# A change to a kernel

A Trainium2 kernel in Tile. Each change is traced through the code before it is run; then its result is given, and at the end why.

## The inputs

From the reference program:

~~~python
kernel_name = 'mk_pixart_resid_d1_seqx_r4_b2ca75'
~~~

The reference program's inputs, by name, type and shape:

~~~text
x: float32 [2, 1024, 256]
cond_1024: float32 [2, 256]
ctx_1024: float32 [2, 77, 256]
L0_xcond_attn1_wq: float32 [256, 1024]
L0_xcond_attn1_wk: float32 [256, 1024]
L0_xcond_attn1_wv: float32 [256, 1024]
L0_xcond_attn1_wo: float32 [1024, 256]
L0_xcond_attn1_bo: float32 [256]
L0_xcond_attn2_wq: float32 [256, 1024]
L0_xcond_attn2_wk: float32 [256, 1024]
L0_xcond_attn2_wv: float32 [256, 1024]
L0_xcond_attn2_wo: float32 [1024, 256]
L0_xcond_attn2_bo: float32 [256]
L0_xcond_ff_w1: float32 [256, 2048]
L0_xcond_ff_b1: float32 [2048]
L0_xcond_ff_w2: float32 [1024, 256]
L0_xcond_ff_b2: float32 [256]
L0_xcond_norm1_w: float32 [256, 512]
L0_xcond_norm1_b: float32 [512]
L0_xcond_norm2_w: float32 [256, 512]
L0_xcond_norm2_b: float32 [512]
L0_xcond_norm3_w: float32 [256, 512]
L0_xcond_norm3_b: float32 [512]
L0_ffn_w1: float32 [1024, 256]
L0_ffn_b1: float32 [1024]
L0_ffn_w2: float32 [256, 1024]
L0_ffn_b2: float32 [256]
~~~

## The kernel

This version passes the check below. Parts that the changes do not touch are left out, as marked.

~~~python
from contextlib import ExitStack
import concourse.bass as bass
import concourse.tile as tile
from concourse import mybir
from concourse.masks import make_identity
from concourse._compat import with_exitstack
FP = mybir.dt.float32
BF = mybir.dt.bfloat16
I32 = mybir.dt.int32
AF = mybir.ActivationFunctionType
ALU = mybir.AluOpType
AX = mybir.AxisListType
ET = mybir.EngineType
P = 128
B, S, D = 2, 1024, 256
CTX = 77
H, DH = 16, 64
NP = H // 2
INNER = H * DH
DFF = 4 * D
F = 1024
NT = B * S // P
TB = S // P
DC = D // P
# ... lines 25 to 28 left out
def block_kernel(ctx: ExitStack, tc: tile.TileContext, a: dict, out: bass.AP):
    nc = tc.nc
    PSUM = bass.MemoryType.PSUM
    def g(name):
        return a["L0_" + name]
    ps2 = ctx.enter_context(tc.tile_pool(name="ps2", bufs=2, space=PSUM))
    def two_banks(name):
        return ps2.tile([P, 1024], FP, tag="s", name=name)
    const = ctx.enter_context(tc.tile_pool(name="const", bufs=1))
    small = ctx.enter_context(tc.tile_pool(name="small", bufs=2))
    hpool = ctx.enter_context(tc.tile_pool(name="hT", bufs=2))
    w8 = ctx.enter_context(tc.tile_pool(name="w8", bufs=2))
    dram = ctx.enter_context(
        tc.tile_pool(name="dram", bufs=1, space=bass.MemoryType.DRAM)
    )
    r_sb = const.tile([P, NT, D], FP, name="r_sb")
# ... lines 45 to 47 left out
    ident_bf = const.tile([P, P], BF, name="ident_bf")
# ... lines 49 to 71 left out
    def normed(dst, src, mv, rstd, i):
        nc.vector.tensor_scalar(
            dst, src, mv[:, i, 0:1], rstd[:, i : i + 1], ALU.subtract, ALU.mult
        )
    class Norm:
        def __init__(self, n, b, xnp, tag="xn"):
            self.n, self.b, self.xnp, self.tag = n, b, xnp, tag
            self.mv = small.tile([P, TB, 2], FP, tag="mv8", name="mv")
            self.r = small.tile([P, TB], FP, tag="r8", name="r8")
            self.nm = small.tile([P, TB], FP, tag="nm8", name="nm8")
            self.xn = {}
        def stats(self, t):
            st = small.tile([P, 6], FP, tag="st6", name="st")
            nc.vector.bn_stats(st, r_sb[:, self.b * TB + t, :])
            nc.vector.bn_aggr(self.mv[:, t, :], st)
        def root(self):
            w = small.tile([P, TB], FP, tag="w8", name="w8")
            nc.vector.tensor_scalar_add(w, self.mv[:, :, 1], EPS)
            newton_rsqrt(self.r, w, TB)
# ... lines 91 to 93 left out
        def root_on_pool(self, lo, n):
            w = small.tile([P, TB], FP, tag="w8", name="w8")[:, :n]
            t = small.tile([P, TB], FP, tag="nr8", name="nr")[:, :n]
# ... lines 97 to 106 left out
        def centred(self, t):
            half = t // 4
            if t % 4 == 0:
                self.xn[half] = self.xnp.tile([P, 4, D], FP, tag=self.tag, name="xn")
            nc.scalar.activation(
                self.xn[half][:, t % 4, :], r_sb[:, self.b * TB + t, :], AF.Identity,
                bias=self.nm[:, t : t + 1], scale=self.r[:, t : t + 1],
            )
        def transposes(self, half, c, bank):
            if half == 0 and c == 0:
                self.hT = hpool.tile([P, DC, S], FP, tag="hT", name=f"h{self.n}T_{self.b}")
            for i in range(4):
                nc.tensor.transpose(
                    bank[:, i * P : (i + 1) * P],
                    self.xn[half][:, i, c * P : (c + 1) * P],
# ... lines 122 to 134 left out
    NU = B * NP * 2
    SLOTS = TB // 2
    LAG = 7
    gu_stack = ExitStack()
    gu = gu_stack.enter_context(tc.tile_pool(name="gu", bufs=2))
    with ExitStack() as sa:
        p1 = sa.enter_context(tc.tile_pool(name="self1", bufs=1))
        p2 = sa.enter_context(tc.tile_pool(name="self2", bufs=2))
        p3 = sa.enter_context(tc.tile_pool(name="self3", bufs=16))
        psx = sa.enter_context(tc.tile_pool(name="psx", bufs=1, space=PSUM))
# ... lines 145 to 147 left out
        qTs, kTs, vs, aTs, pavs, wides, mbs = {}, {}, {}, {}, {}, {}, {}
        POOL_KB = 5
        SQ = 32
        md = [dram.tile([1024], FP, name=f"md{u}") for u in range(NU)]
        td = [dram.tile([2, 1024], FP, name=f"td{u}") for u in range(NU)]
        sT, maccs, paccs, rinvs, tots, few = {}, {}, {}, {}, {}, {}
        wqs, wks, wvs, wos = {}, {}, {}, {}
        def load_pair(n):
            at = n % NP * P
            for held, w in ((wks, "wk"), (wqs, "wq")):
                held[n] = p2.tile([P, DC, P], FP, tag=w, name=w)
                nc.sync.dma_start(
                    out=held[n],
# ... lines 161 to 178 left out
        vec = p1.tile([NV, P], FP, name="vec")
# ... lines 180 to 182 left out
        ctx_sb = w8.tile([CTX, B, D], FP, tag="aT", name="ctx_sb")
# ... lines 184 to 217 left out
        def piece_bank(name):
            return psx.tile([P, 512], FP, tag="f", name=name)
# ... lines 220 to 223 left out
        def project(b, pair, which, half):
            held, w = (qTs, wqs) if which == "q" else (kTs, wks)
            at = (b, pair)
            w = w[b * NP + pair]
            if half == 0:
                pool = w8 if which == "q" else p2
                held[at] = pool.tile([P, S], FP, tag=which + "T", name=which + "T")
            pp = piece_bank("pp")
# ... lines 232 to 236 left out
            o = held[at][:, half * 512 : (half + 1) * 512]
# ... lines 238 to 241 left out
        def values(b, grp, t):
            if t == 0:
                vs[b, grp] = w8.tile([P, TB, 2 * P], FP, tag="v", name="v")
            pp = piece_bank("pv1")
# ... lines 246 to 256 left out
        def back_to_tokens(b, grp, t):
            aT = aTs[b, grp]
            last = (b, grp) == (B - 1, NP // 2 - 1)
            po = two_banks("po_last")[:, :512] if last else piece_bank("po")
# ... lines 261 to 267 left out
                    )
            rv = r_sb[:, b * TB + t : b * TB + t + 2, :]
            due.append(lambda: nc.vector.tensor_tensor(
                rv, po.rearrange("p (t d) -> p t d", d=D), rv, ALU.add
            ))
        def place(u):
            return u // (2 * NP), u // 2 % NP, u % 2
        def scores(u, kb):
            b, pair, qh = place(u)
            sc = two_banks("sc")
            for j in range(2):
                rows = slice(j * DH, (j + 1) * DH)
                nc.tensor.matmul(
                    sc[:, j * 512 : (j + 1) * 512],
                    lhsT=kTs[b, pair][rows, kb * P : (kb + 1) * P],
                    rhs=qTs[b, pair][rows, qh * 512 : (qh + 1) * 512],
                    start=True,
                    stop=True,
                )
            sT[u, kb] = p3.tile([P, 1024], FP, tag="sT", name="sT")
            return sc
        def running_max(u, kb, sc):
            if kb == 1:
                maccs[u] = p1.tile([P, 1024], FP, tag="macc", name="macc")
            if kb:
                old = sT[u, 0] if kb == 1 else maccs[u]
                nc.vector.tensor_tensor(maccs[u], old, sc, ALU.max)
        def max_turned(u):
            wides[u] = p1.tile([P, 1024], FP, tag="wide", name="wide")
            nc.vector.transpose(wides[u], maccs.pop(u))
        def max_folded(u):
            quarters = small.tile([P, 4, SQ], FP, tag="mq", name="mq")
            nc.vector.tensor_reduce(
                quarters[:, 0, :], wides[u].rearrange("p (i k) -> p i k", k=SQ), AX.X, ALU.max
            )
            for i in range(1, 4):
                nc.vector.tensor_reduce(
                    quarters[:SQ, i, :], quarters[i * SQ : (i + 1) * SQ, 0, :].unsqueeze(2),
                    AX.X, ALU.max,
                )
            col = small.tile([SQ, SQ], FP, tag="mcol", name="mcol")
            nc.vector.tensor_reduce(
                col, quarters[:SQ, :, :].rearrange("p i k -> p k i"), AX.X, ALU.max
            )
            row = small.tile([SQ, SQ], FP, tag="mrow", name="mrow")
            nc.vector.transpose(row, col)
            nc.sync.dma_start(out=md[u].rearrange("(p k) -> p k", k=SQ), in_=row)
            nc.sync.dma_start(out=wides[u], in_=md[u].partition_broadcast(P))
# ... lines 316 to 326 stand in the diff
            t = sT[u, kb]
            nc.scalar.activation(t, t, AF.Exp)
            if u == NU - 1:
                return
            if kb == 1:
                paccs[u] = p2.tile([P, 1024], FP, tag="pacc", name="pacc")
            if kb:
                old = sT[u, 0] if kb == 1 else paccs[u]
                nc.gpsimd.tensor_tensor(paccs[u], old, t, ALU.add)
        def times_v(u, kb):
            b, pair, qh = place(u)
            if kb == 0:
                pavs[u] = psx.tile([P, 512], FP, tag="av", name="pav")
            for j in range(2):
                at = pair % 2 * P + j * DH
                nc.tensor.matmul(
                    pavs[u][j * DH : (j + 1) * DH, :],
                    lhsT=vs[b, pair // 2][:, kb, at : at + DH],
                    rhs=sT[u, kb][:, j * 512 : (j + 1) * 512],
                    start=(kb == 0),
                    stop=(kb == TB - 1),
                )
            del sT[u, kb]
        def home(u):
            b, pair, qh = place(u)
            return aTs[b, pair // 2][:, pair % 2, qh * 512 : (qh + 1) * 512]
        def evacuated(u):
            b, pair, qh = place(u)
            if pair % 2 == 0 and qh == 0:
                aTs[b, pair // 2] = w8.tile([P, 2, S], FP, tag="aT", name="aT")
            nc.scalar.copy(home(u), pavs.pop(u))
        def sums_by_ones(tot, src, start, stop):
            for j in range(2):
                nc.tensor.matmul(
                    tot[j * DH : (j + 1) * DH, :512],
                    lhsT=ones[:, :DH],
                    rhs=src[:, j * 512 : (j + 1) * 512],
                    start=start,
                    stop=stop,
                )
        def sums_in_quarters(tot, src):
            for i in range(4):
                nc.tensor.matmul(
                    tot[i * SQ : (i + 1) * SQ, :256],
                    lhsT=ones[:, :SQ],
                    rhs=src[:, i * 256 : (i + 1) * 256],
                    start=True,
                    stop=True,
# ... lines 375 to 387 stand in the diff
                out=td[u][0, :].rearrange("(i n) -> i n", n=256),
                in_=rinvs[u].rearrange("(i k) n -> i k n", k=SQ)[:, 0, :256],
            )
            few[u] = small.tile([P, 8], FP, tag="few", name="few")
            nc.sync.dma_start(out=few[u], in_=td[u][0, :].rearrange("(p i) -> p i", i=8))
        def inverted_packed(u):
            t = few.pop(u)
            nc.vector.reciprocal(t, t)
            nc.sync.dma_start(out=td[u][1, :].rearrange("(p i) -> p i", i=8), in_=t)
            for j in range(2):
                nc.sync.dma_start(
                    out=rinvs[u][j * DH : (j + 1) * DH, :],
                    in_=td[u][1, j * 512 : (j + 1) * 512].partition_broadcast(DH),
                )
        def inverted(u, part):
            at = slice(part * P, (part + 1) * P)
            nc.vector.reciprocal(rinvs[u][:, at], rinvs[u][:, at])
        def normalised(u):
            nc.gpsimd.tensor_tensor(home(u), home(u), rinvs.pop(u), ALU.mult)
        h1T, mvs, rws, xns, pts = {}, {}, {}, {}, {}
        def first_stats(b, half):
            st = small.tile([P, 4, 6], FP, tag="st4", name="st")
            mv = mvs[b, half] = p1.tile([P, 4, 2], FP, tag="mv4", name="mv", bufs=4)
            rw = rws[b, half] = p1.tile([P, 3, 4], FP, tag="rw4", name="rw", bufs=4)
            for i in range(4):
                nc.vector.bn_stats(st[:, i, :], r_sb[:, b * TB + 4 * half + i, :])
                nc.vector.bn_aggr(mv[:, i, :], st[:, i, :])
            nc.vector.tensor_scalar(rw[:, 0, :], mv[:, :, 1], 1.0 + EPS, EPS * EPS, ALU.mult, ALU.add)
            nc.vector.tensor_scalar_add(rw[:, 1, :], mv[:, :, 1], EPS)
        def first_root(b, half):
            first_sqrt(b, half)
            first_inverse(b, half)
        def first_sqrt(b, half):
            rw = rws[b, half]
            nc.scalar.sqrt(rw[:, :2, :], rw[:, :2, :])
        def first_inverse(b, half):
            mv, rw = mvs[b, half], rws[b, half]
            nc.vector.reciprocal(rw[:, :2, :], rw[:, :2, :])
            nc.vector.scalar_tensor_tensor(
                rw[:, 2, :], mv[:, :, 0], -1.0, rw[:, 0, :], ALU.mult, ALU.mult
            )
        def first_xn(b, half, on_act):
            xn = xns[b, half] = p3.tile([P, 1024], FP, tag="sT", name="xn").rearrange(
                "p (i d) -> p i d", d=D
            )
            mv, rw = mvs[b, half], rws[b, half]
            for i in range(4):
                src = r_sb[:, b * TB + 4 * half + i, :]
                if on_act:
                    nc.scalar.activation(
                        xn[:, i, :], src, AF.Identity,
                        bias=rw[:, 2, i : i + 1], scale=rw[:, 0, i : i + 1],
                    )
                else:
                    normed(xn[:, i, :], src, mv, rw[:, 0, :], i)
        def first_turned(b, half):
            if b not in h1T:
                h1T[b] = hpool.tile([P, DC, S], FP, tag="hT", name=f"h1T_{b}")
            pt = pts[b, half] = two_banks("pt_ln")
            for c in range(DC):
                for i in range(4):
                    at = c * 512 + i * P
                    nc.tensor.transpose(
                        pt[:, at : at + P], xns[b, half][:, i, c * P : (c + 1) * P], ident
                    )
        def first_T(b, half):
            pt = pts.pop((b, half))
            for c in range(DC):
                nc.scalar.activation(
                    h1T[b][:, c, half * 512 : (half + 1) * 512],
                    pt[:, c * 512 : (c + 1) * 512],
# ... lines 459 to 462 left out
        def first_y(b, half):
            for i in range(4):
                v = r_sb[:, b * TB + 4 * half + i, :]
                nc.gpsimd.tensor_scalar(
                    v, v, mvs[b, half][:, i, 0:1], rws[b, half][:, 1, i : i + 1],
                    ALU.subtract, ALU.mult,
                )
        def shift_scale(n):
            pe = piece_bank("pe")
# ... lines 472 to 493 left out
        HK = H * CTX
        HALF = HK // 2
        REST = HALF - 4 * P
        KB = B * CTX
        GU = 10 * D
        gd = [dram.tile([P, DC, HK], FP, name=f"gd{b}") for b in range(B)]
        ud = [dram.tile([HK, D], FP, name=f"ud{b}") for b in range(B)]
        cT = const.tile([P, DC, B, CTX], FP, name="cT")
        cross_home = [gu.tile([P, GU], FP, tag="gu", name=f"cw{i}") for i in range(2)]
        class CrossPair:
            def __init__(self, pair):
                self.pair = pair
                home, at = cross_home[pair % 2], 0
                def part(n):
# ... lines 508 to 510 left out
                self.w = {k: part(DC * P) for k in ("wk", "wv", "wq")}
                self.g = home[:, : 2 * DC * KB]
                assert 2 * DC * KB <= at
                self.wo = part(D)
                self.kv, self.wqT = part(2 * KB), part(D)
                self.u = home[:, at - D : at - D + 2 * B * D]
                assert at + 2 * B * D - D <= GU
# ... lines 518 to 527 left out
            def keys_values(self):
                pk = piece_bank("pk2")
# ... lines 530 to 538 left out
            def queries_turned(self):
                pt = piece_bank("pt_wq")
                for c in range(DC):
                    at = slice(c * P, (c + 1) * P)
                    nc.tensor.transpose(pt[:, at], self.w["wq"][:, at], ident)
                nc.scalar.mul(self.wqT, pt[:, :D], QSCALE)
            def g_heads(self):
                pg = psx.tile([P, 1024], FP, tag="mb", name="pg")
                for c in range(DC):
                    for j in range(2):
                        rows = slice(j * DH, (j + 1) * DH)
                        nc.tensor.matmul(
                            pg[:, j * 512 + c * KB : j * 512 + (c + 1) * KB],
                            lhsT=self.wqT[rows, c * P : (c + 1) * P],
                            rhs=self.kv[rows, :KB],
                            start=True,
                            stop=True,
                        )
                nc.scalar.copy(
                    self.g.rearrange("p (j x) -> p j x", j=2),
                    pg.rearrange("p (j x) -> p j x", j=2)[:, :, : DC * KB],
                )
                gv = self.g.rearrange("p (j c b k) -> p j c b k", j=2, c=DC, b=B)
                for j in range(2):
                    at = (2 * self.pair + j) * CTX
                    for b in range(B):
                        nc.sync.dma_start(out=gd[b][:, :, at : at + CTX], in_=gv[:, j, :, b, :])
            def u_heads(self):
                pu = psx.tile([P, 1024], FP, tag="mb", name="pu2")
                for b in range(B):
                    for j in range(2):
                        rows = slice(j * DH, (j + 1) * DH)
                        nc.tensor.matmul(
                            pu[:CTX, j * 512 + b * D : j * 512 + (b + 1) * D],
                            lhsT=self.kv[rows, KB + b * CTX : KB + (b + 1) * CTX],
                            rhs=self.wo[rows, :],
                            start=True,
                            stop=True,
                        )
                nc.scalar.copy(self.u[:CTX, :], pu[:CTX, :])
                for j in range(2):
                    at = (2 * self.pair + j) * CTX
                    for b in range(B):
                        nc.sync.dma_start(
                            out=ud[b][at : at + CTX, :],
                            in_=self.u[:CTX, (j * B + b) * D : (j * B + b + 1) * D],
                        )
        def context_turned():
            pt = piece_bank("pt_c")
            for b in range(B):
                for c in range(DC):
                    at = (b * DC + c) * P
                    nc.tensor.transpose(
                        pt[:, at : at + CTX], ctx_sb[:, b, c * P : (c + 1) * P], ident[:CTX, :CTX]
                    )
            nc.scalar.copy(
                cT.rearrange("p c b k -> p b c k"),
# ... lines 596 to 606 stand in the diff
                at = half * HALF
                nc.sync.dma_start(
                    out=Us[b][:, half * 5 : half * 5 + 4, :],
                    in_=ud[b][at : at + 512, :].rearrange("(c p) d -> p c d", p=P),
                )
                nc.sync.dma_start(
# ... lines 613 to 630 stand in the diff
            scs2[n, half] = sc
        def cross_shifted(n, half):
            sc = scs2.pop((n, half))
            sv = sc.rearrange("p (i x) -> p i x", i=2)[:, :, : HB * CTX].rearrange(
                "p i (h k) -> p i h k", k=CTX
            )
            m = small.tile([P, 2, HB], FP, tag="m8", name="m8")
            nc.vector.tensor_reduce(m, sv, AX.X, ALU.max)
            prs2[n, half] = p3.tile([P, 1024], FP, tag="sT", name="pr2")
            ph = prs2[n, half][:, :HALF].rearrange("p (h k) -> p h k", k=CTX)
            nc.vector.tensor_tensor(
                ph.rearrange("p (i h) k -> p i h k", i=2),
                sv,
                m.unsqueeze(3).to_broadcast([P, 2, HB, CTX]),
                ALU.subtract,
            )
        def cross_exp(n, half):
            ph = prs2[n, half][:, :HALF]
            nc.scalar.activation(ph, ph, AF.Exp)
        def cross_divided(n, half):
            ph = prs2[n, half][:, :HALF].rearrange("p (h k) -> p h k", k=CTX)
            tot = small.tile([P, 2 * HB], FP, tag="t8", name="t8")
            nc.vector.tensor_reduce(tot, ph, AX.X, ALU.add)
            nc.vector.reciprocal(tot, tot)
            nc.gpsimd.tensor_tensor(
                ph, ph, tot.unsqueeze(2).to_broadcast([P, 2 * HB, CTX]), ALU.mult
            )
        pT2s = {}
        def cross_turned(n, part):
            pt = psx.tile([P, 1024], FP, tag="mb", name="pt_a") if part == 0 else piece_bank("pt_b")
            i, w = 0, REST if part else P
            for half in range(2):
                for c in ([4] if part else range(4)):
                    nc.tensor.transpose(
                        pt[:w, i * P : (i + 1) * P],
                        prs2[n, half][:, c * P : c * P + w],
                        ident,
                    )
                    i += 1
            t = pT2s[n, part] = p3.tile([P, 1024], FP, tag="sT", name="pT2")
            if part == 0:
                nc.scalar.copy(t[:, :512], pt[:, :512])
                nc.vector.tensor_copy(t[:, 512:], pt[:, 512:])
            else:
                nc.scalar.copy(t[:w, : 2 * P], pt[:w, : 2 * P])
                del prs2[n, 0], prs2[n, 1]
        def cross_out(n):
            b = n // TB
            po = psx.tile([P, 512], FP, tag="av", name="po2")
            for half in range(2):
                for c in range(5):
                    part, i, w = (1, half, REST) if c == 4 else (0, half * 4 + c, P)
                    nc.tensor.matmul(
                        po[:, :D],
                        lhsT=pT2s[n, part][:w, i * P : (i + 1) * P],
# ... lines 686 to 694 left out
        def norm_piece(n, b, half, c):
            bank = piece_bank("pt_n")
            norms[n, b].transposes(half, c, bank)
            norms[n, b].scaled(half, c, bank)
        def norm_begin(n, b):
            pool, tag = (p1, "xn") if (n, b) == (1, 0) else (p3, "sT")
            norms[n, b] = Norm(n, b, pool, tag)
        pieces, inner, extras = {}, {}, {}
        def at_slot(held, slot, *job):
            held.setdefault(slot, []).append(job)
        NG = B * NP // 2
        NS = NU * SLOTS
        for n in range(NG):
            b, grp = n // (NP // 2), n % (NP // 2)
            at = 4 * SLOTS * n
            for k in range(4):
                which, half = "kq"[k // 2], k % 2
                pieces[at + k if n else at + 4 + k] = (project, b, 2 * grp + 1, which, half)
                pieces[at + 28 + k if n < NG - 1 else NS + 8 + k] = (back_to_tokens, b, grp, 2 * k)
# ... lines 714 to 730 left out
        at_slot(extras, 5, add_row, TB, TB, bo1)
# ... lines 732 to 744 left out
        for t in range(TB):
# ... lines 746 to 749 left out
        at_slot(extras, first + 8, lambda: norms[1, 0].root_on_pool(0, TB))
        for k in range(4):
            at_slot(inner, first + (16, 20, 28, 32)[k], norm_piece, 1, 0, k // 2, k % 2)
        at_slot(extras, 112, load_g, 0)
        at_slot(extras, 112, load_u, 0)
        tail = {NS: [(0, 0)], NS + 1: [(0, 1)], NS + 2: [(1, 0)], NS + 3: [(1, 1)],
                NS + 4: [(2, 0)], NS + 5: [(2, 1)]}
        first_stats(0, 0)
        first_sqrt(0, 0)
        pv = piece_bank("pv")
        for i in range(24):
            nc.tensor.transpose(pv[:, P : 2 * P], ident, ident)
        nc.tensor.transpose(pv[:, :NV], vec, ident[:NV, :NV])
        first_inverse(0, 0)
        nc.vector.tensor_copy(vecT, pv[:, :NV])
        for n in range(3):
            v = vecT[:, 4 * n : 4 * n + DC]
            nc.vector.tensor_scalar_add(v, v, 1.0)
        first_xn(0, 0, True)
        first_y(0, 0)
        shift_scale(0)
        first_turned(0, 0)
        first_T(0, 0)
        first_stats(0, 1)
        first_root(0, 1)
        first_xn(0, 1, False)
        first_y(0, 1)
        project(0, 0, "k", 0)
        first_turned(0, 1)
        project(0, 0, "q", 0)
        first_T(0, 1)
        add_row(0, TB, bo1)
        due = []
        def exponentials(old):
            for at in old:
                shifted(*at)
                exponential(*at)
        def settle():
            while due:
                due.pop(0)()
        for slot in range(NS + 12):
            u, q = slot // SLOTS, slot % SLOTS
            new = [(u, 2 * q + i, scores(u, 2 * q + i)) for i in range(2)] if slot < NS else []
            for v, kb, sc in new:
                nc.scalar.copy(sT[v, kb], sc)
            v, k = (slot - LAG + 1) // SLOTS, (slot - LAG + 1) % SLOTS
            old = [(v, 2 * k + i) for i in range(2)] if 0 <= v < NU else []
            if q:
                settle()
            for job in inner.pop(slot, []):
                job[0](*job[1:])
            if q == 2 and 0 <= u - 1 < NU:
                max_placed(u - 1)
            for at in tail.get(slot, []):
                cross_scores(*at)
            fold = q == 0 and 0 <= u - 1 < NU
            if q == 2:
                for at in new:
                    running_max(*at)
            late = q == 2 and slot < NS
# ... lines 810 to 815 stand in the diff
                for at in new:
# ... lines 817 to 828 stand in the diff
                for i in range(2):
                    if w == NU - 1:
                        if k + i == 0:
                            tots[w] = piece_bank("tot_last")
                        sums_by_ones(tots[w], sT[w, 2 * k + i], k + i == 0, k == SLOTS - 1 and i == 1)
                    times_v(w, 2 * k + i)
# ... lines 835 to 850 stand in the diff
                n = slot - NS - 7
                cross_turned(n, 0)
                cross_turned(n, 1)
                cross_added(n, cross_out(n))
            if slot in pieces:
# ... lines 856 to 863 stand in the diff
                settle()
        assert not extras and not inner and max(pieces) < NS + 12
        mid, after = {}, {}
        norm_begin(1, 1)
        for t in range(TB):
            at_slot(after, (3, 3, 3, 3, 4, 4, 5, 5)[t], lambda t=t: norms[1, 1].stats(t))
            at_slot(*((after, 4), (mid, 5), (after, 6), (mid, 7))[t // 2],
                    lambda t=t: norms[1, 1].centred(t))
        at_slot(after, 3, lambda: norms[1, 1].root_on_pool(0, 4))
        at_slot(after, 5, lambda: norms[1, 1].root_on_pool(4, 4))
        for k in range(4):
            at_slot((mid, after)[k % 2], (6, 8)[k // 2], norm_piece, 1, 1, k // 2, k % 2)
            at_slot(after, 13 + k // 2, add_row, TB + 2 * k, 2, bo2)
        at_slot(after, 3, norm_begin, 2, 0)
        for t in range(TB):
            at_slot(after, 6 + t // 2, lambda t=t: norms[2, 0].stats(t))
            at_slot(*((after, 11), (mid, 12), (after, 12), (mid, 13))[t // 2],
                    lambda t=t: norms[2, 0].centred(t))
        at_slot(after, 9, lambda: norms[2, 0].root_on_pool(0, TB))
        for k in range(4):
            at_slot((mid, after)[k % 2], 13 + k // 2, norm_piece, 2, 0, k // 2, k % 2)
        ffw1 = []
        for c in range(DC):
            t = w8.tile([P, 2 * DFF], FP, tag="v", name=f"ffw1_{c}")
            nc.sync.dma_start(out=t, in_=g("xcond_ff_w1")[c * P : (c + 1) * P, :])
            ffw1.append(t)
        ffw2 = w8.tile([P, DFF // P, D], FP, tag="aT", name="ffw2")
        nc.sync.dma_start(out=ffw2, in_=g("xcond_ff_w2").rearrange("(c p) n -> p c n", p=P))
        w1T = w8.tile([P, DC, F], BF, tag="qT", name="w1T")
        w2T = w8.tile([P, F // P, D], BF, tag="qT", name="w2T")
        raws = {}
        for name in ("w1", "w2"):
            raws[name] = [
                p2.tile([P, 1024], FP, tag="kT" if name == "w1" else "pacc", name="raw")
                for _ in range(2)
            ]
            for i in range(2):
                if name == "w1":
                    src = g("ffn_w1").rearrange("(c p) d -> p c d", p=P)[:, 4 * i : 4 * i + 4, :]
                    dst = raws[name][i].rearrange("p (c d) -> p c d", d=D)
                else:
                    src = g("ffn_w2")[i * P : (i + 1) * P, :]
                    dst = raws[name][i]
                nc.sync.dma_start(out=dst, in_=src)
        sws, wqs8 = {}, {}
        parts = {}
        def ternary_sum(name, i):
            if i == 0:
                parts[name] = small.tile([P, 2], FP, tag="wpart", name="wpart")
            junk = p3.tile([P, 1024], FP, tag="sT", name="junk")
            nc.scalar.activation(
                junk, raws[name][i], AF.Abs, accum_out=parts[name][:, i : i + 1]
            )
            if i:
                nc.vector.tensor_tensor(
                    parts[name][:, 0:1], parts[name][:, 0:1], parts[name][:, 1:2], ALU.add
                )
        def ternary_scale(name):
            pm = piece_bank("pm")
            nc.tensor.matmul(
                pm[:, 0:1], lhsT=ones, rhs=parts[name][:, 0:1], start=True, stop=True
            )
            sw = sws[name] = const.tile([P, 1], FP, name="sw_" + name)
            nc.vector.tensor_scalar(sw, pm[:, 0:1], 1.0 / (F * D), 1e-5, ALU.mult, ALU.max)
            inv = parts[name] = small.tile([P, 1], FP, tag="winv", name="winv")
            nc.vector.reciprocal(inv, sw)
            wqs8[name] = p1.tile([P, 2048], BF, tag="macc" if name == "w1" else "wide", name="wq")
        def ternary_clip(name, i, low, engine):
            t = raws[name][i]
            if low:
                engine.tensor_scalar(t, t, -1.0, MAGIC, ALU.max, ALU.add)
            else:
                engine.tensor_scalar(t, t, parts[name], 1.0, ALU.mult, ALU.min)
        def ternary_round(name, i):
            nc.vector.tensor_scalar(
                wqs8[name][:, i * 1024 : (i + 1) * 1024], raws[name][i], MAGIC, None,
                ALU.subtract,
# ... lines 941 to 947 stand in the diff
                else:
                    at = i % 2 * F + (4 * k + i // 2) * P
                nc.tensor.transpose(pt[:, i, :], wq[:, at : at + P], ident_bf)
            if name == "w1":
                nc.scalar.copy(w1T[:, k, :], pt.rearrange("p f q -> p (f q)"))
            else:
                nc.scalar.copy(
                    w2T[:, 4 * k : 4 * k + 4, :].rearrange("p a d -> p (a d)"),
                    pt.rearrange("p f q -> p (f q)"),
                )
# ... lines 958 to 964 stand in the diff
        at_slot(after, 12, ternary_round, "w1", 0)
        for n, name, i in ((11, "w1", 1), (13, "w2", 0), (14, "w2", 1)):
            at_slot(after, n, ternary_clip, name, i, False, nc.vector)
            at_slot(after, n, ternary_clip, name, i, True, nc.vector)
            at_slot(after, n, ternary_round, name, i)
        for n in range(3, NT + 1):
            if n < NT:
                cross_scores(n, 0)
                cross_shifted(n, 0)
            for job in mid.pop(n, []):
                job[0](*job[1:])
            cross_turned(n - 1, 0)
            if n < NT:
                cross_exp(n, 0)
# ... lines 979 to 992 stand in the diff
            for job in after.pop(n, []):
                job[0](*job[1:])
        assert not mid and not after
    gu_stack.close()
    pst = ctx.enter_context(tc.tile_pool(name="pst", bufs=2, space=PSUM))
    psa = ctx.enter_context(tc.tile_pool(name="psa", bufs=2, space=PSUM))
    def bank_t(shape=(P, 512), dt=FP, name="t"):
        return pst.tile(list(shape), dt, tag="t", name=name)
    def bank_a(name="acc"):
        return psa.tile([P, 512], FP, tag="a", name=name)
    class Plan:
        LATENCY = 0.15
        MARGIN = 0.5
        def __init__(self):
            self.steps, self.rings = [], {}
        def add(self, engine, us, fn, after=(), rank=0.0, ring=None):
            self.steps.append((engine, us, fn, [s for s in after if s is not None], rank, ring))
            return len(self.steps) - 1
        def run(self, bufs):
            frees = {}
            for s, step in enumerate(self.steps):
                for a in step[3]:
                    if self.steps[a][5]:
                        frees.setdefault(a, []).append(s)
            taken = {ring: [] for ring in bufs}
            end, free = {}, dict.fromkeys(("PE", "ACT", "DVE", "POOL"), 0.0)
            left = set(range(len(self.steps)))
            def ready(s):
                engine, us, fn, after, rank, ring = self.steps[s]
                if any(a not in end for a in after):
                    return None
                need = list(after)
                if ring and len(taken[ring]) >= bufs[ring]:
                    old = frees[taken[ring][-bufs[ring]]]
                    if any(a not in end for a in old):
                        return None
                    need += old
                wait = self.MARGIN if engine == "PE" else self.LATENCY
                late = (wait * (self.steps[a][0] != engine) for a in need)
                return max([free[engine]] + [end[a] + l for a, l in zip(need, late)])
            while left:
                best = None
                for engine in free:
                    times = [
                        (ready(s), s) for s in left if self.steps[s][0] == engine
                    ]
                    times = [(t, s) for t, s in times if t is not None]
                    if times:
# ... lines 1041 to 1047 left out
                engine, us, fn, after, rank, ring = self.steps[s]
# ... lines 1049 to 1053 left out
    sw1, sw2 = sws["w1"], sws["w2"]
    with (
        tc.tile_pool(name="glu", bufs=2) as gp,
        tc.manual_schedule(engines={ET.PE, ET.DVE, ET.Activation, ET.Pool}),
    ):
# ... lines 1059 to 1072 left out
        stats3 = [
            plan.add("DVE", 0.6, lambda t=t: norm3.stats(t), rank=50 + t) for t in range(TB)
# ... lines 1075 to 1077 left out
        for t in range(TB):
# ... lines 1079 to 1097 left out
        def residual(t):
# ... lines 1099 to 1102 left out
            if at and t + 6 < NT:
                load_again(t + 6)
        pre = {}
        for t in range(0, NT, 2):
            i = t - TB
            waits = centred3[i : i + 2] if i >= 0 else []
            pre[t] = pre[t + 1] = plan.add("POOL", 2.6, lambda t=t: residual(t), waits, t)
        class Group:
# ... lines 1111 to 1114 left out
            def begin(self):
# ... lines 1116 to 1124 left out
                self.qz = gp.tile([P, 2, D], BF, tag="qz", name="qz", bufs=3)
# ... lines 1126 to 1129 left out
            def centred(self, i):
# ... lines 1131 to 1134 left out
                nc.vector.tensor_scalar(
                    self.z[:, i, :], rv, self.mv[:, i, 0:1], None, ALU.subtract
# ... lines 1137 to 1186 left out
            def times(self, i, src, scale):
                self.tmp = getattr(self, "tmp", {})
                n = src.free_size()
# ... lines 1190 to 1194 left out
            def integers(self, i, dst):
                t = self.tmp.pop((i, dst.free_size()))
                nc.vector.tensor_scalar(dst, t, MAGIC, MAGIC, ALU.add, ALU.subtract)
                if self.on_dve(i):
                    nc.vector.tensor_scalar(dst, dst, 127.0, -128.0, ALU.min, ALU.max)
            def turn_z(self):
                pt = self.pz = bank_t((P, 2, DC, P), BF, "pt_z")
                for i in range(self.n):
                    for c in range(DC):
                        nc.tensor.transpose(
                            pt[:, i, c, :], self.qz[:, i, c * P : (c + 1) * P], ident_bf
                        )
            def keep_z(self):
                self.zT = gp.tile([P, 2, DC, P], BF, tag="zT", name="zT", bufs=3)
                nc.scalar.copy(self.zT[:, : self.n], self.pz[:, : self.n])
            def inner(self, i):
                pu = self.bank[i] = two_banks("pu1")
# ... lines 1212 to 1227 left out
            def squares(self, i):
                sq = gp.tile([P, F], BF, tag="sq", name="sq", bufs=1)
# ... lines 1230 to 1236 left out
            def hidden(self, i):
                self.qh[i] = gp.tile([P, F], BF, tag="qh", name="qh", bufs=3)
                self.integers(i, self.qh[i])
            def turn_h(self, i):
                pt = self.bank[i] = bank_t((P, F // P, P), BF, "pt_q")
                for k in range(F // P):
                    nc.tensor.transpose(
                        pt[:, k, :], self.qh[i][:, k * P : (k + 1) * P], ident_bf
                    )
            def keep_h(self, i):
                self.hqT[i] = gp.tile([P, F // P, P], BF, tag="hqT", name="hqT", bufs=3)
# ... lines 1248 to 1265 left out
            def steps(self, added):
                n, add = self.n, plan.add
                r, rp, q_rank = (
                    rank.get(self.t0, usual) for rank, usual in (
# ... lines 1270 to 1328 left out
        class Piece:
# ... lines 1330 to 1334 left out
            def up(self, f):
                n, b = self.n * P, self.t0 // TB
                at0 = self.t0 % TB * P
                hT = (norms[2, 0] if b == 0 else norm3).hT
                pu = self.pu[f] = two_banks("pu")
# ... lines 1340 to 1375 left out
            def steps(self, rank, groups):
# ... lines 1377 to 1379 left out
                for f in range(FS):
                    u = add(
                        "PE", max(0.86 * n, 1.55), lambda f=f: self.up(f),
                        [first] + (turns3 if r >= TB else []), rank + f / FS, "s",
# ... lines 1384 to 1389 left out
                for k in range(n):
                    o = add(
                        "PE", 3.42, lambda k=k: self.down(k), gates + [first], rank + 1 + (k + 0.7) / max(n, 3) + DOWN.get(r, 0), "a"
# ... lines 1393 to 1429 left out
~~~

## The check

Each version is built for the chip and then run in the instruction-level simulator with its race detector on. The run must end, and the outputs must be finite and agree with the reference within bounds. A version can fail by a data race, a semaphore race, a deadlock, NaN or inf, wrong values, a read of memory that it has not written, or a refusal by the build. The simulator fills memory that was never written with NaN and refuses most reads of bytes that still belong to an earlier tile. Tile gives a tile its slot at its first write; tiles of one tag take their slots in the order in which the code first writes them, while other ready work may be reordered; a deadlock over slots is found when the kernel is built.

## Change 1, to the kernel above

~~~diff
--- before.py
+++ after.py
@@ -316,11 +316,10 @@
         def max_placed(u):
             mbs[u] = psx.tile([P, 1024], FP, tag="mb", name="mb")
             nc.scalar.copy(mbs[u], wides[u])
-            if u < NU - 1:
-                t = sT[u, POOL_KB]
-                nc.gpsimd.tensor_tensor(t, t, wides[u], ALU.subtract)
+            t = sT[u, POOL_KB]
+            nc.gpsimd.tensor_tensor(t, t, wides[u], ALU.subtract)
         def shifted(u, kb):
-            if kb == POOL_KB and u < NU - 1:
+            if kb == POOL_KB:
                 return
             nc.vector.tensor_tensor(sT[u, kb], sT[u, kb], mbs[u], ALU.subtract)
         def exponential(u, kb):
@@ -375,13 +374,10 @@
                 )
         def summed(u):
             if u in paccs:
-                tots[u] = two_banks("tot")
-                if u < NU - 2:
-                    sums_in_quarters(tots[u], paccs.pop(u))
-                else:
-                    sums_by_ones(tots[u], paccs.pop(u), True, True)
+                tots[u] = piece_bank("tot_f") if u == NU - 3 else two_banks("tot")
+                sums_in_quarters(tots[u], paccs.pop(u))
             rinvs[u] = p1.tile([P, 512], FP, tag="rinv", name="rinv")
-            n = 256 if u < NU - 2 else 512
+            n = 256 if u < NU - 1 else 512
             nc.scalar.copy(rinvs[u][:, :n], tots.pop(u)[:, :n])
         def sums_packed(u):
             nc.sync.dma_start(
@@ -596,11 +592,26 @@
                 pt.rearrange("p (b c k) -> p b c k", b=B, c=DC)[:, :, :, :CTX],
             )
         Gs, Us = {}, {}
+        HB = 4
+        PIECE = HB * CTX
         def load_g(b):
-            Gs[b] = gu.tile([P, GU], FP, tag="gu", name="G")[:, : DC * HK].rearrange(
-                "p (c k) -> p c k", c=DC
-            )
-            nc.sync.dma_start(out=Gs[b], in_=gd[b])
+            if b == 0:
+                t = gu.tile([P, GU], FP, tag="gu", name="G")
+                held = [t[:, : 8 * PIECE]]
+            else:
+                held = [
+                    p1.tile([P, 1024], FP, tag=tag, name="G1")[:, : n * PIECE]
+                    for tag, n in (("macc", 3), ("wide", 3), ("xn", 2))
+                ]
+            at = 0
+            flat = gd[b].rearrange("p c k -> p (c k)")
+            for t in held:
+                n = t.free_size()
+                nc.sync.dma_start(out=t, in_=flat[:, at : at + n])
+                Gs.setdefault(b, []).extend(
+                    t[:, k : k + PIECE] for k in range(0, n, PIECE)
+                )
+                at += n
         def load_u(b):
             Us[b] = gu.tile([P, GU], FP, tag="gu", name="U").rearrange("p (c d) -> p c d", d=D)
             for half in range(2):
@@ -613,18 +624,16 @@
                     out=Us[b][:REST, half * 5 + 4, :], in_=ud[b][at + 512 : at + HALF, :]
                 )
         norms, prs2, scs2 = {}, {}, {}
-        HB = 4
         def cross_scores(n, half):
             b, qb = n // TB, n % TB
             hT = norms[1, b].hT
             sc = two_banks("sc2")
             for i in range(2):
-                at = (half * 2 + i) * HB * CTX
                 for c in range(DC):
                     nc.tensor.matmul(
-                        sc[:, i * 512 : i * 512 + HB * CTX],
+                        sc[:, i * 512 : i * 512 + PIECE],
                         lhsT=hT[:, c, qb * P : (qb + 1) * P],
-                        rhs=Gs[b][:, c, at : at + HB * CTX],
+                        rhs=Gs[b][c * 4 + half * 2 + i],
                         start=(c == 0),
                         stop=(c == DC - 1),
                     )
@@ -810,6 +819,9 @@
             if not late:
                 exponentials(old)
             settle()
+            for at in tail.get(slot, []):
+                cross_shifted(*at)
+                cross_exp(*at)
             if fold:
                 max_turned(u - 1)
             if q != 2:
@@ -817,12 +829,9 @@
                     running_max(*at)
             if fold:
                 max_folded(u - 1)
-            for at in tail.get(slot, []):
-                cross_shifted(*at)
-                cross_exp(*at)
             for at in tail.get(slot - 1, []):
                 cross_divided(*at)
-            if q == 1 and 0 <= u - 3 < NU - 2:
+            if q == 1 and 0 <= u - 3 < NU - 1:
                 inverted_packed(u - 3)
             w, k = (slot - LAG) // SLOTS, (slot - LAG) % SLOTS
             if 0 <= w < NU:
@@ -835,16 +844,13 @@
                 if k == SLOTS - 1:
                     evacuated(w)
             if slot == NS + 6:
+                normalised(NU - 2)
                 summed(NU - 1)
                 for part in range(4):
                     inverted(NU - 1, part)
                 normalised(NU - 1)
             elif q == 2 and 0 <= u - 3 < NU - 2:
                 normalised(u - 3)
-            elif slot == NS + 5:
-                for part in range(4):
-                    inverted(NU - 2, part)
-                normalised(NU - 2)
             for job in extras.pop(slot, []):
                 job[0](*job[1:])
             if slot in (NS + 7, NS + 8):
@@ -856,8 +862,7 @@
                 pieces[slot][0](*pieces[slot][1:])
             if q == 0 and 0 <= u - 3 < NU - 1:
                 summed(u - 3)
-                if u - 3 < NU - 2:
-                    sums_packed(u - 3)
+                sums_packed(u - 3)
             if late:
                 exponentials(old)
             if slot >= NS:
@@ -941,7 +946,8 @@
             )
         def ternary_turned(name, k):
             wq = wqs8[name]
-            pt = psx.tile([P, 8, P], BF, tag="f", name="pt_w")
+            pool, tag = (ps2, "s") if (name, k) == ("w2", 1) else (psx, "f")
+            pt = pool.tile([P, 8, P], BF, tag=tag, name="pt_w")
             for i in range(8):
                 if name == "w1":
                     at = i * D + k * P
@@ -958,7 +964,8 @@
         for k, name in enumerate(("w1", "w2")):
             for i in range(2):
                 at_slot(after, 7 + 2 * k + i, ternary_sum, name, i)
-                at_slot((mid, after)[i], (15, 16)[k], ternary_turned, name, i)
+                if (k, i) != (1, 1):
+                    at_slot((mid, after)[i], (15, 16)[k], ternary_turned, name, i)
             at_slot(mid, (10, 12)[k], ternary_scale, name)
         at_slot(after, 10, ternary_clip, "w1", 0, False, nc.gpsimd)
         at_slot(after, 11, ternary_clip, "w1", 0, True, nc.gpsimd)
@@ -979,14 +986,16 @@
                 cross_divided(n, 0)
                 cross_scores(n, 1)
                 cross_shifted(n, 1)
+                if n == TB // 2:
+                    load_g(1)
                 if n == TB - 1:
-                    load_g(1)
+                    load_u(1)
             cross_turned(n - 1, 1)
             if n < NT:
                 cross_exp(n, 1)
+            if n == NT:
+                ternary_turned("w2", 1)
             po = cross_out(n - 1)
-            if n - 1 == TB - 1:
-                load_u(1)
             if n < NT:
                 cross_divided(n, 1)
             cross_added(n - 1, po)
~~~

### Trace

1. The diff, hunk by hunk.
   - `max_placed`/`shifted`: the Pool subtraction on `sT[u, 5]` now covers u = 31.
   - `summed`: quarters for every u in `paccs`; u = 29 moves from tag "s" to tag "f"; `rinvs` copies 256 columns up to u = 30.
   - `load_g`: G of batch 0 in a "gu" slot, G of batch 1 in p1 tags "macc", "wide" and "xn"; `Gs[b]` becomes a list of eight pieces.
   - `cross_scores`: indexes that list.
   - `cross_shifted`/`cross_exp` of the tail move before `max_turned` in the slot loop; `inverted_packed` and `sums_packed` now serve u = 30, and its `normalised` moves to NS + 6.
   - `ternary_turned("w2", 1)`: tag "s", called explicitly at n = 16.
   - `load_g(1)` moves to n = 4, `load_u(1)` to n = 7 before `cross_out(7)`.

2. Pool subtraction for u = 31. NS = 128, so `max_placed(31)` runs at slot 130. `sT[31, 5]` was copied from its scores at slot 126. `wides[31]` was reloaded by `max_folded(31)` at slot 128. The exponential of kb 5 has (slot-6)%4 = 2 and slot 132. `shifted` returns for kb 5, so exactly one subtraction happens. Both operands are SBUF, which Pool may touch. The first exponentials of u = 31 come at slot 130, after the placement in code. This closes.

3. Sums for u = 29, 30 and 31. `exponential` builds `paccs` for u < 31, complete for 30 at slot 129. `summed(29)` is at slot 128 and `summed(30)` at slot 132. Quarter i writes partitions 32i to 32i+31, columns 0 to 255, from source columns 256i onward. The flat DRAM row is then the 1024 sums in order, and `inverted_packed` reads back `j * 512` onward for head j. Both halves of `rinvs[30]`, all 512 columns, are rewritten before the multiply. For u = 31 no `paccs` exists, `tots[31]` comes from `sums_by_ones`, and n = 512 applies. Each quarter writes its own PSUM quadrant with `start=True`; the Trainium skill's PSUM page makes the cleared region the bank by written quadrants, so no quarter clears another's.

4. Does u = 30 get each stage once and in order? Evacuated at slot 130 ((130-7) = 123 = 4·30+3); `summed` and `sums_packed` at 132; `inverted_packed(30)` at 133 (u-3 = 30 < 31); `normalised(30)` at 134 before `summed(31)`. Tag "rinv" has one buffer: `rinvs[29]` ends at slot 130, `rinvs[30]` lives 132 to 134, and `rinvs[31]` comes after its pop. `few` and `td` are indexed below 32. No block of the old NS+5 branch is left needed.

5. Tag "f" around the end. `tot_f` is written at slot 128 and drained by the ScalarE copy in the same call. `tot_last` is first written at slot 131, (131-7)//4 = 31 with k = 0, and drained at 134. Could a tag "f" tile be needed in between? The printed pieces stop at 127 (n = 6: 96+28+3) and resume at 136; `summed(30)` uses `two_banks`. Some piece schedules are left out and cannot be judged, but `tot_f` frees itself without depending on them.

6. Moved tail. At slot 128 `cross_shifted(0, 0)` takes an "sT" slot before `times_v(30, 2)` and `times_v(30, 3)`. Live tiles: kb 2 to 7 of u = 30 (6), 8 of u = 31, 1 new: 15 of 16. At slot 129: 4+8+2 = 14. The move reads only `sc2`, whose matmuls are already emitted, and frees a bank earlier.

7. Layout of G. PIECE = 4·77 = 308 and HK = 1232 = 4·308, so flat piece c·4+quarter is chunk c, heads 4·quarter onward. The old offset `(half * 2 + i) * HB * CTX` gives the same quarter. Batch 0 takes 8·308 = 2464 of 2560 columns. Batch 1 takes 924, 924 and 616 columns of 1024-column tiles; offsets run 0, 924, 1848 and end at 2464. All eight pieces exist under `Gs[1]`. The tags already hold 4096 bytes each, so no space is added.

8. Sources and slots of the G1 load. `gd[1]` is written by the same `g_heads` calls that write `gd[0]`, and the unchanged `load_g(0)` at slot 112 relies on those; G1 follows. "macc" ended with `maccs.pop(31)`, "wide" with `max_placed(31)`, and "xn" with the norm (1, 0) transposes that tail scores already use. All lie before n = 4.
   In "gu", the order becomes G0, U0, U1. `load_u(1)` follows `cross_scores(7, 1)`, the last reader of G0, so U1 takes that slot while `cross_out(7)` still reads U0.

9. Does G1 collide with `wqs8`? The tile for "w1" has tag "macc", 2048 bf16 = 4096 bytes, and its first write is `ternary_round("w1", 1)` at after 11. G1 "macc" is read until `cross_scores(15, 1)` (piece 2, half 1, i = 0). Code order puts the new tile's first write ahead of those reads. The slot is released only after all accessors, so the rounding waits, and the question is a cycle rather than an overwrite.

10. Following the cycle. `cross_scores(12..15)` need norm (1, 1) hT, done at 8, G1, and "s" banks freed by `cross_shifted`, which is DVE work independent of rounding. Other ready DVE work may pass the stalled rounding.
    The sharper danger is tag "f", one buffer: `ternary_turned("w1", 0)` at mid 15 needs the rounded weights, which need `cross_scores(15, 1)`, emitted later. Everything after it in "f", namely `pt_b` of n = 14, stalls too. Does `cross_scores(15, 1)` need `pt_b`? Its "s" slot is that of (14, 1), freed by `cross_shifted(14, 1)` in the previous trip; it needs no "f", "av" or "mb" tile. So it runs, the pieces are released, rounding follows, then `pt_w`, then `pt_b`. The norm (2, 0) pieces in "f" are all at 13 and 14, ahead of `pt_w`.

11. "w2" takes "wide", first written at after 13, with readers pieces 3 to 5, also ending at `cross_scores(15, 1)`. `ternary_turned("w2", 0)` is at mid 16, past all of them. "sT" pressure: (15, 0) and (15, 1) take `pr2` tiles, but the scores themselves need none, and `cross_shifted(14, 1)` depends only on tiles freed before `pt_w`. `raws`, "wpart" and "winv" (two buffers, two names) are not reused by the stalled work. This also closes.

12. `ternary_turned("w2", 1)`: 8·128 bf16 = 2048 bytes in a 4096-byte "s" tile, unit step and even runs, so the transpose stays in one bank. The `(k, i) != (1, 1)` guard leaves exactly one call, at n = 16, and `mid`/`after` still empty out. Its ScalarE copy drains the bank before later `two_banks` users.

13. Weighing. No wrong index, missing writer or double stage was found. The riskiest access is G1 sharing "macc" and "wide" with weights first written at n = 11 and 13 in code, before the last G1 reads. It closes because `cross_scores(15, 1)` only needs the bank that `cross_shifted(14, 1)` frees. The remaining risk is a slot deadlock through left-out lines. The forecast is a pass.

Verdict before the run: it passes the check (chance of passing: 84 in 100).

### Result

The version deadlocked.

~~~text
DeadlockException: Deadlock detected!
Tile wq_6554 (needed by I-6670, InstTensorScalarPtr from kernel.py::943) is waiting for a slot of tag 'macc' of pool 'self1' (bufs=1); all of that tag's slots are held by G1_6105.
Tile pt_b_6715 (needed by I-6716, InstMatmult from kernel.py::673) is waiting for a slot of tag 'f' of pool 'psx' (bufs=1); all of that tag's slots are held by pm_6682.
If the tiles on a line above must be live at the same time, raise bufs= for their tag or give some of them another tag.
  line 1435, in kernel: with _tile.TileContext(nc) as tc:
~~~

## Trying a fix

`wq_6554` wants the only "macc" slot, held by `G1_6105`. `ternary_round("w1", 1)`, emitted at after 11, first writes it, yet `cross_scores` reads G1 up to (15, 1). The next line names `pt_b_6715` waiting in "f" behind `pm_6682`, the bank of `ternary_scale("w2")` at mid 12. Its only reader is a VectorE `tensor_scalar`, emitted after the stalled rounding; likely it is held behind it, as are the `cross_shifted` calls that free "s" banks for the remaining scores. Step 10 assumed such work passes. The new `("macc", 3), ("wide", 3)` line set this off; "wide" has the same fault for "w2". The weights need space free before n = 11. In "gu", U0 ends at `cross_out(7)`, and both weights take 8192 of its 10240 bytes, while G1 keeps its place.

~~~diff
--- before.py
+++ after.py
@@ -933,5 +933,7 @@
             inv = parts[name] = small.tile([P, 1], FP, tag="winv", name="winv")
             nc.vector.reciprocal(inv, sw)
-            wqs8[name] = p1.tile([P, 2048], BF, tag="macc" if name == "w1" else "wide", name="wq")
+            if not wqs8:
+                both = gu.tile([P, 4096], BF, tag="gu", name="wq")
+                wqs8.update(w1=both[:, :2048], w2=both[:, 2048:])
         def ternary_clip(name, i, low, engine):
             t = raws[name][i]
~~~

The order in "gu" becomes G0, U0, U1, weights. U1 takes the slot of G0 after `cross_scores(7, 1)`, and the weights take the slot of U0 after `cross_out(7)`, emitted at n = 8, so the rounding at 11 waits only on earlier work. The tag does not grow. The last weight read is at n = 16, before `gu_stack.close()`. A second deadlock or race in stages the stopped build never reached remains possible, but a pass is likelier. Chance of passing: 85 in 100.

The patched version passed the check.

The run confirms that moving both weight tiles to "gu" removes the deadlock; the patched version was not run on a chip. This cures the fault: the rounding no longer waits for later G1 reads, and G1 keeps its place. In exchange the weights wait for the slot of U0, and both share one slot until n = 16. That `cross_out(7)` ends U0 rests partly on left-out lines. No run tested the "wide" half alone.

## Why change 1 failed

A tile's first write waits until every accessor of the slot's earlier tile is done, so in a one-buffer tag a read of the earlier tile that comes after that write in code must not depend on the write or be held behind it. A slot-blocked write seems here also to hold back its engine's later work, as it does where `manual_schedule` fixes that engine's order; this is inferred, since the `pm` reader has no dependence on `wq`.

Before change 1, "macc" was free because `maccs.pop(u)` had ended its use and G1 lived in "gu".

On a chip. The build stops while the instructions are being ordered, so no program exists and nothing reaches a chip.

The trace in hindsight. Step 9 found the right pair, `wq` behind G1 in "macc". Step 10 closed it wrongly with "Other ready DVE work may pass the stalled rounding". It then began its "f" search at `ternary_turned("w1", 0)` in trip 15 and never visited `pm = piece_bank("pm")` at `mid` 12, one trip after the rounding.

Even by step 10's own account, the transposes of `ternary_turned("w1", 0)` stand before `cross_scores(15, 1)` on TensorE and need the rounded weights; a pass there also needed TensorE to reorder (not run).

Step 11 closed "wide" on the same assumption; it has the same lifetime overlap, which the patched version removes too. Step 13 repeats the false closing.

To carry over. When a long-lived tile moves into a one-buffer tag, compare its last read with the next tile's first write in code order. If the write comes first, do not rely on later work passing it: follow each engine's next instructions and every one-buffer PSUM tag they drain.
